# A change to a kernel

A Trainium2 kernel in raw Bass. Each change is traced through the code before it is run; then its result is given, and at the end why.

## The inputs

The reference program's inputs, by name, type and shape:

~~~text
x: float32 [32, 112, 256]
ctx_1024: float32 [32, 375, 256]
g_xattn: float32 [1]
g_ffn: float32 [1]
L0_xattn_Wq: float32 [64, 256]
L0_xattn_bq: float32 [64]
L0_xattn_Wk: float32 [64, 256]
L0_xattn_bk: float32 [64]
L0_xattn_Wv: float32 [256, 256]
L0_xattn_bv: float32 [256]
L0_ffn_Wr: float32 [256, 8]
L0_ffn_norm_w: float32 [8, 256]
L0_ffn_Wg: float32 [8, 256, 512]
L0_ffn_Wu: float32 [8, 256, 512]
L0_ffn_Wd: float32 [8, 512, 256]
L0_ffn_f_norm: float32 [256]
L0_ffn_fWg: float32 [256, 128]
L0_ffn_fWu: float32 [256, 128]
L0_ffn_fWd: float32 [128, 256]
~~~

## The kernel

This version passes the check below. Parts that the changes do not touch are left out, as marked.

~~~python
import numpy as np
import concourse.bass as bass
from concourse import mybir
from contextlib import ExitStack
F32 = mybir.dt.float32
F32R = mybir.dt.float32r
I32 = mybir.dt.int32
U32 = mybir.dt.uint32
ALU = mybir.AluOpType
ACT = mybir.ActivationFunctionType
AX = mybir.AxisListType
B, S, H, C = 32, 112, 256, 375
KC = C // 3
QK = 64
E, F, FB = 8, 512, 128
E2 = E + 2
CAP = 1024
N = B * S
G = 4
UNIT = 256
COLS = E * CAP // 128
FCOLS = 32
TABLE = COLS + FCOLS
UNITS = 48
PAY = 272
W_FB, W_INV, W_NONE = H + E, H + E + 1, H + E + 2
DUMMY = UNIT
LN_EPS, RMS_EPS = 1e-5, 1e-6
class Chain:
    def __init__(self, engine, sem):
        self.engine, self.sem, self.n = engine, sem, 0
    def put(self, ins):
        ins.then_inc(self.sem, 1)
        self.n += 1
    def link(self, ins):
        self.put(ins)
        self.engine.wait_ge(self.sem, self.n)
    def wait(self):
        self.engine.wait_ge(self.sem, self.n)
    def restart(self):
        if self.n:
            self.engine.wait_ge(self.sem, self.n)
            self.engine.sem_clear(self.sem)
            self.n = 0
def settle(engine, sem):
    engine.sem_inc(sem, 1)
class Counts:
    def __init__(self, engine, j):
        self.engine, self.j, self.kept = engine, j, {}
# ... lines 50 to 55 left out
    def wait(self, sem, a, c):
        v = self(a, c)
        if not isinstance(v, int) or v > 0:
            self.engine.wait_ge(sem, v)
def build(nc, x, ctx_rows, g2, wqT, bq, wkT, bk, wvT, bv, wr, norms, wg, wu, wd, fwg, fwu, fwd, out):
    stack = ExitStack()
    with stack:
        def sb(name, shape, dt=F32):
            return stack.enter_context(nc.sbuf_tensor(name, shape, dt))
        def sem(name):
            return stack.enter_context(nc.semaphore(name))
        payload = nc.dram_tensor("payload", [N, PAY], F32).ap()
        ident = sb("ident", [128, 128])
        before = sb("before", [S, S])
        ones = sb("ones", [128, 128])
# ... lines 71 to 73 left out
        iota_f = sb("iota_f", [128, 128])
        rev8 = sb("rev8", [S, E])
        ids = sb("ids", [S, G])
        ids_i = sb("ids_i", [S, G], I32)
# ... lines 78 to 85 stand in the diff
        wk_sb = sb("wk_sb", [128, 2, QK])
        wv_sb = sb("wv_sb", [128, 2, H])
        wr_sb = sb("wr_sb", [128, 2, E])
        bq_sb = sb("bq_sb", [QK, 1])
        bk_sb = sb("bk_sb", [QK, 1])
        bv_sb = sb("bv_sb", [S, H])
        norms_sb = sb("norms_sb", [128, E + 1, 2])
        x_sb = sb("x_sb", [S, 4, H])
        ctx_sb = sb("ctx_sb", [KC, 4, 3, H])
        stat1 = sb("stat1", [S, 2, 6])
        mv1 = sb("mv1", [S, 2, 2])
        arg1 = sb("arg1", [S, 2, 1])
        rs1 = sb("rs1", [S, 2, 1])
        y_sb = sb("y_sb", [S, 2, H])
        yT = sb("yT", [128, 2, S])
        ctxT = sb("ctxT", [128, 2, C])
        kpT = sb("kpT", [QK, C])
        qpT = sb("qpT", [QK, S])
        z_sb = sb("z_sb", [KC, 2, 3, S])
        avT = sb("avT", [128, 2, S])
        xb = sb("xb", [S, 2, H])
        x1 = sb("x1", [S, 2, H])
        stat2 = sb("stat2", [S, 2, 6])
        mv2 = sb("mv2", [S, 2, 2])
        arg3 = sb("arg3", [S, 2, 3])
# ... lines 111 to 116 stand in the diff
        inv_g = sb("inv_g", [S, G])
        m12 = sb("m12", [S, 2, G])
        eq = sb("eq", [S, G, E])
        rest = sb("rest", [S, G, E])
        mi3 = sb("mi3", [S, G, 3])
        oh = sb("oh", [S, G, 2, E])
        cnt = sb("cnt", [S, G, E], F32R)
        cnt2 = sb("cnt2", [S, G, E2], F32R)
        carry = sb("carry", [S, E2], F32R)
        carry2 = sb("carry2", [S, E2], F32R)
# ... lines 127 to 132 stand in the diff
        pm = sb("pm", [S, G, 2, E])
        pos = sb("pos", [S, G, 2])
        drop = sb("drop", [S, G, 2])
        ovf = sb("ovf", [S, G])
        keep = sb("keep", [S, G])
        cpos = sb("cpos", [S, G, 3])
# ... lines 139 to 142 left out
        hot_lo = sb("hot_lo", [S, G * 3, 128], F32R)
        hot_col = sb("hot_col", [S, G * 3, TABLE], F32R)
        table = sb("table", [128, TABLE])
# ... lines 146 to 166 left out
        hg = [sb(f"hg{s}", [128, PAY]) for s in range(2)]
        w_now = sb("w_now", [128, 2])
        wi_now = sb("wi_now", [128, 2])
        norm_now = sb("norm_now", [128, 2])
        hw = sb("hw", [128, 2, H])
# ... lines 172 to 174 left out
        yo = sb("yo", [128, 2, H])
        bank = [stack.enter_context(nc.psum_tensor(f"bank{i}", [128, 512], F32)) for i in range(8)]
        ps_c0, ps_c1 = bank[0], bank[1]
        ps_q, ps_k, ps_s, ps_v, ps_o, ps_r = bank[2:8]
        r_logit = ps_r[0:S, 0:E]
        r_pos = ps_r[0:S, 32:32 + G * E].rearrange("p (g e) -> p g e", e=E)
        r_pos2 = ps_r[0:S, 64:64 + G * E2].rearrange("p (g e) -> p g e", e=E2)
        r_tab = ps_r[:, 128:128 + TABLE]
# ... lines 183 to 189 stand in the diff
        s = {n: sem(n) for n in names}
        x_in = [sem(f"x_in{i}") for i in range(4)]
        ctx_in = [sem(f"ctx_in{i}") for i in range(4)]
        h_out = [sem(f"h_out{i}") for i in range(2)]
        base_out = [sem(f"base_out{i}") for i in range(2)]
        hg_in = [sem(f"hg_in{i}") for i in range(2)]
        added = [sem(f"added{i}") for i in range(2)]
        gate_ps = [sem(f"gate_ps{i}") for i in range(4)]
        up_ps = [sem(f"up_ps{i}") for i in range(4)]
        gel_ok = [sem(f"gel_ok{i}") for i in range(4)]
# ... lines 200 to 206 stand in the diff
                body(j)
            for j in range(loop[1], last):
                body(j)
        def there(j, k, off):
            return not isinstance(j, int) or 0 <= G * j + k + off < B
        def group_there(j, off):
            return not isinstance(j, int) or 0 <= j + off <= LAST
        block = stack.enter_context(nc.Block())
        @block.sync
        def _(sp):
            with nc.allow_non_contiguous_dma(reason="small constants"):
                sp.dma_start(gates[:], g2.rearrange("(o a) -> o a", o=1).to_broadcast([128, 2])).then_inc(s["const_in"], 16)
                sp.dma_start(bq_sb[:], bq.rearrange("(p o) -> p o", o=1)).then_inc(s["const_in"], 16)
                sp.dma_start(bk_sb[:], bk.rearrange("(p o) -> p o", o=1)).then_inc(s["const_in"], 16)
# ... lines 221 to 238 stand in the diff
                sp.dma_start(wg_sb[q][:], wg[e].rearrange("(k p) f -> p k f", p=128)).then_inc(w_in, 16)
                sp.dma_start(wu_sb[q][:], wu[e].rearrange("(k p) f -> p k f", p=128)).then_inc(w_in, 16)
                sp.dma_start(wd_sb[q][:], wd[e].rearrange("(k p) d -> p k d", p=128)).then_inc(w_in, 16)
            def steps(j):
# ... lines 243 to 250 stand in the diff
                        n.wait(s["h_ok"], 4, k)
# ... lines 252 to 261 stand in the diff
            expert_weights(0, 0, s["w_in0"])
            expert_weights(1, 1, s["w_in1"])
            sp.dma_start(fwg_sb[:], fwg.rearrange("(k p) f -> p k f", p=128)).then_inc(s["fw_in"], 16)
            sp.dma_start(fwu_sb[:], fwu.rearrange("(k p) f -> p k f", p=128)).then_inc(s["fw_in"], 16)
            sp.dma_start(fwd_sb[:], fwd.rearrange("(k p) d -> p k d", p=128)).then_inc(s["fw_in"], 16)
            groups(sp, steps, first=2)
            with sp.Fori(1, E // 2) as i:
                for q in range(2):
                    sp.wait_ge(s["exp_done"], sp.snap(2 * i + (q - 1)))
                    for buf, src, kk in ((wg_sb, wg, 2), (wu_sb, wu, 2), (wd_sb, wd, 4)):
                        sp.dma_start(buf[q][:], src[bass.ds(2 * i + q, 1)].rearrange("o (k p) f -> p (o k) f", p=128)).then_inc(s[f"w_in{q}"], 16)
            for p in range(2):
                sp.wait_ge(base_out[p], 16 * B // 2)
        @block.gpsimd
        def _(pool):
            own = Chain(pool, s["pool_own"])
            gp = nc.gpsimd
            own.put(gp.memset(ones[:], 1.0))
# ... lines 280 to 288 stand in the diff
            own.put(gp.memset(cnt2[:].bitcast(F32), 0.0))
            own.put(gp.memset(carry[:].bitcast(F32), 0.0))
            own.put(gp.memset(carry2[:].bitcast(F32), 0.0))
            own.link(gp.memset(zeros[:], 0.0))
            own.put(gp.affine_select(out=ident[:], in_=ones[:], compare_op=ALU.is_equal, fill=0.0, base=0,
                                     pattern=[[-1, 128]], channel_multiplier=1))
            own.link(gp.affine_select(out=before[:], in_=ones[0:S, 0:S], compare_op=ALU.is_gt, fill=0.0, base=0,
                                      pattern=[[1, S]], channel_multiplier=-1))
# ... lines 297 to 337 stand in the diff
            pool.wait_ge(s["ext_out"], 16 * (B // G))
            pool.wait_ge(s["fill_out"], 16)
            for p in range(2):
                pool.wait_ge(h_out[p], 16 * B // 2)
                pool.wait_ge(base_out[p], 16 * B // 2)
            def gather(col):
                own.link(gp.tensor_copy(gidx_now[:], gidx[:, bass.ds(col, 2)]))
                for i in range(2):
                    gp.indirect_dma_start(out=hg[i][:], out_offset=None, in_=payload,
                                          in_offset=bass.IndirectOffsetOnAxis(ap=gidx_now[:, i:i + 1], axis=0)).then_inc(hg_in[i], 16)
# ... lines 348 to 351 left out
            with pool.Fori(0, n_units) as g:
# ... lines 353 to 355 left out
                g1 = pool.snap(g + 1)
# ... lines 357 to 359 left out
                pool.wait_ge(s["gT_ps"], g1)
                pool.wait_ge(s["hw_ok"], g1)
                gather(nxt)
                pool.wait_ge(s["yo_ok"], pool.snap(g + 2))
                settle(pool, s["settled"])
                for i in range(2):
                    gp.indirect_dma_start(out=out, out_offset=bass.IndirectOffsetOnAxis(ap=sidx_now[:, i:i + 1], axis=0),
                                          in_=yo[:, i, :], in_offset=None, compute_op=ALU.add).then_inc(added[i], 16)
# ... lines 368 to 374 left out
        def _(act_e):
            sc = nc.scalar
            act_e.wait_ge(s["const_in"], 16 * N_CONST)
            sc.activation(tg[:], gates[:], ACT.Tanh).then_inc(s["c_tanh"], 1)
            act_e.wait_ge(s["c_tanh"], 1)
            sc.activation(wv_sb[:], wv_sb[:], ACT.Copy, scale=tg[:, 0:1]).then_inc(s["c_tanh"], 1)
# ... lines 381 to 424 stand in the diff
                        act_e.wait_ge(act_ok[f - 2], g1)
                    sc.activation(gel[:, f % 2, :], bank[1 + f % 2][:, 0:UNIT], ACT.Gelu).then_inc(gel_ok[f], 1)
            n_exp = act_e.value_load(cum_i[0:1, E:E + 1], min_val=E, max_val=UNITS - 2)
            with act_e.Fori(0, n_exp) as g:
                unit(g, 4)
            n_all = act_e.value_load(cum_i[0:1, E + 1:E + 2], min_val=E + 1, max_val=UNITS - 1)
            with act_e.Fori(n_exp, n_all) as g:
                unit(g, 1)
        @block.vector
        def _(dve):
            own = Chain(dve, s["dve_own"])
            v = nc.vector
            dve.sem_inc(s["yo_ok"], 1)
# ... lines 438 to 448 left out
            def stats1(n, k, off):
                slot, p = (k + off) % 4, (k + off) % 2
                n.wait(x_in[slot], 16, 16 * ((k + off) // 4 + 1))
                own.link(v.bn_stats(stat1[:, p, :], x_sb[:, slot, :]))
                v.bn_aggr(mv1[:, p, :], stat1[:, p, :]).then_inc(s["st1"], 1)
            def normal1(n, k, off):
                slot, p = (k + off) % 4, (k + off) % 2
                n.wait(s["rs1_ok"], 4, k + off + 1)
                v.tensor_scalar(y_sb[:, p, :], x_sb[:, slot, :], mv1[:, p, 0:1], rs1[:, p, :],
                                ALU.subtract, ALU.mult).then_inc(s["y_ok"], 1)
            def ctx_half(n, k, off):
                n.wait(s["c0_ps"], 4, k + off + 1)
                v.tensor_copy(ctxT[:, 0, :], ps_c0[:, 0:C]).then_inc(s["c0_ok"], 1)
            def top2():
# ... lines 463 to 479 left out
                v.tensor_tensor(cnt[:], oh[:, :, 0, :], oh[:, :, 1, :], ALU.add).then_inc(s["top_ok"], 1)
# ... lines 481 to 483 left out
            def one_pos(n, src, psem, rsem, dst):
                n.wait(s[psem], 1, 0)
                v.tensor_tensor(pm[:], oh[:], src.unsqueeze(2).to_broadcast([S, G, 2, E]), ALU.mult).then_inc(s[rsem], 1)
                n.wait(s[rsem], 1, 0)
                own.link(v.tensor_reduce(out=dst, in_=pm[:], axis=AX.X, op=ALU.add))
            def overflow(n):
                own.link(v.tensor_scalar(drop[:], pos[:], float(CAP), None, ALU.is_ge))
                own.link(v.tensor_reduce(out=ovf[:], in_=drop[:], axis=AX.X, op=ALU.max))
                own.link(v.tensor_scalar(keep[:], ovf[:], -1.0, 1.0, ALU.mult, ALU.add))
                own.put(v.tensor_copy(cnt2[:, :, E:E + 1], ovf[:].unsqueeze(2)))
                v.tensor_tensor(cnt2[:, :, 0:E], cnt[:].bitcast(F32), keep[:].unsqueeze(2).to_broadcast([S, G, E]),
                                ALU.mult).then_inc(s["cnt2_ok"], 1)
                own.wait()
                n.wait(s["cnt2_ok"], 1, 0)
            def slots(n):
                own.put(v.tensor_scalar(pen[:, :, 0:2], ovf[:].unsqueeze(2).to_broadcast([S, G, 2]), 16384.0, float(E * CAP), ALU.mult, ALU.add))
                own.put(v.tensor_scalar(pen[:, :, 2:3], keep[:].unsqueeze(2), 16384.0, float(E * CAP), ALU.mult, ALU.add))
                own.link(v.scalar_tensor_tensor(cpos[:], mi3[:], -float(CAP), cpos[:], ALU.mult, ALU.add))
                own.link(v.tensor_tensor(slot_i[:].rearrange("p (g c) -> p g c", c=3), cpos[:], pen[:], ALU.add))
                own.put(v.tensor_single_scalar(lc_i[:, 0, :], slot_i[:], 127, ALU.bitwise_and))
# ... lines 504 to 509 stand in the diff
                own.link(v.reciprocal(den[:, 1, :], den[:, 0, :]))
                own.link(v.tensor_scalar(den[:, 0, :], den[:, 1, :], tg[0:S, 1:2], None, ALU.mult))
                v.tensor_tensor(extra[:, :, 0:E], wnum[:], den[:, 0, :].unsqueeze(2).to_broadcast([S, G, E]),
                                ALU.mult).then_inc(s["wd_ok"], 1)
            def hots(n):
                for i in range(G * 3):
                    own.put(v.tensor_scalar(hot_lo[:, i, :], iota_f[0:S, :], lc[:, 0, i:i + 1], None, ALU.is_equal))
                    ins = v.tensor_scalar(hot_col[:, i, :], iota_f[0:S, 0:TABLE], lc[:, 1, i:i + 1], ids[:, i // 3:i // 3 + 1],
                                          ALU.is_equal, ALU.mult)
                    if i < G * 3 - 1:
                        own.put(ins)
# ... lines 521 to 530 stand in the diff
                        own.link(v.scalar_tensor_tensor(xb[:, p, :], bv_sb[:], ps_o[0:S, H:H + 1], x_sb[:, slot, :], ALU.mult, ALU.add))
                        n.wait(s["base_ok"], 4, k - 2)
                        v.tensor_tensor(x1[:, p, :], ps_o[0:S, 0:H], xb[:, p, :], ALU.add).then_inc(s["x1_ok"], 1)
# ... lines 534 to 574 stand in the diff
            n = Counts(dve, 0)
            stats1(n, -2, 2)
# ... lines 577 to 587 stand in the diff
            own.link(v.tensor_tensor(empty[:].rearrange("p (u c) -> p u c", c=2), empty[:].rearrange("p (u c) -> p u c", c=2),
                                     dummy_f[:].unsqueeze(1).to_broadcast([128, TABLE // 2, 2]), ALU.mult))
            own.put(v.scalar_tensor_tensor(sidx[:], table[:], -1.0, empty[:], ALU.add, ALU.add))
            dve.wait_ge(s["tot_ps"], 1)
            own.link(v.tensor_scalar(tot_i[:], r_tot[0:1, 0:E + 1], float(UNIT - 1), None, ALU.add))
# ... lines 593 to 602 left out
            own.link(v.tensor_tensor(ucol3[:], ucol3[:], step8[:].unsqueeze(1).to_broadcast([1, UNITS, E]), ALU.mult))
            own.link(v.tensor_reduce(out=ucol_f[:], in_=ucol3[:], axis=AX.X, op=ALU.add))
            own.link(v.scalar_tensor_tensor(ucol[:], iota_f[0:1, 0:UNITS], 2.0, ucol_f[:], ALU.mult, ALU.add))
            own.restart()
            dve.sem_inc(s["plan_ok"], 1)
            def unit(g, e, ft):
                res = W_INV if ft > 1 else W_NONE
                g1 = dve.snap(g + 1)
                g16 = dve.snap(g * 16 + 16)
                for i in range(2):
                    dve.wait_ge(hg_in[i], g16)
                    own.put(v.tensor_copy(w_now[:, i:i + 1], hg[i][:, bass.ds(e + H, 1)]))
                own.wait()
                own.put(v.tensor_tensor(wi_now[:, 0:1], w_now[:, 0:1], hg[0][:, res:res + 1], ALU.mult))
                v.tensor_tensor(wi_now[:, 1:2], w_now[:, 1:2], hg[1][:, res:res + 1], ALU.mult).then_inc(s["wi_ok"], 1)
                dve.wait_ge(s["gT_ps"], g1)
                own.put(v.tensor_scalar(hgT[:, 0, :], bank[0][:, 0:UNIT], norm_now[:, 0:1], None, ALU.mult))
                own.wait()
                v.tensor_scalar(hgT[:, 1, :], bank[0][:, UNIT:2 * UNIT], norm_now[:, 1:2], None, ALU.mult).then_inc(s["gT_ok"], 1)
                for f in range(ft):
                    dve.wait_ge(gel_ok[f], g1)
                    dve.wait_ge(up_ps[f], g1)
                    v.tensor_tensor(act[:, f, :], gel[:, f % 2, :], bank[3 + f % 2][:, 0:UNIT], ALU.mult).then_inc(act_ok[f], 1)
                dve.wait_ge(s["yo_free"], g1)
                dve.wait_ge(s["hw_ok"], g1)
                dve.wait_ge(s["dn_ps"], g1)
                own.put(v.scalar_tensor_tensor(yo[:, 0, :], bank[5][:, 0:H], w_now[:, 0:1], hw[:, 0, :], ALU.mult, ALU.add))
                own.wait()
                v.scalar_tensor_tensor(yo[:, 1, :], bank[6][:, 0:H], w_now[:, 1:2], hw[:, 1, :], ALU.mult, ALU.add).then_inc(s["yo_ok"], 1)
                dve.wait_ge(s["yo_ok"], dve.snap(g + 2))
                settle(dve, s["settled"])
# ... lines 634 to 648 left out
        def _(pe):
            t = nc.tensor
            def mm(o, l, r, first, last):
# ... lines 652 to 668 stand in the diff
                n.wait(s["c1_ok"], 4, c)
                n.wait(s["kp_ok"], 4, c - 1)
                for h in range(2):
                    last = mm(ps_k[0:QK, 0:C], wk_sb[:, h, :], ctxT[:, h, :], h == 0, h == 1)
                last.then_inc(s["kp_ps"], 1)
                n.wait(s["yT_ok"], 4, c)
                for h in range(2):
                    last = mm(ps_q[0:QK, 2 * S:3 * S], wq_sb[:, h, :], yT[:, h, :], h == 0, h == 1)
                last.then_inc(s["qp_ps"], 1)
            def ranks(n, dst, counts, total, n_e, ok, ps):
                n.wait(s[ok], 1, 0)
                mm(dst, before_r[:], counts[:], True, False)
# ... lines 681 to 689 stand in the diff
                        n.wait(s["z_ok"], 4, k)
# ... lines 691 to 707 stand in the diff
                        n.wait(s["hT_ok"], 4, k - 1)
                        for h in range(2):
                            for i in range(3):
# ... lines 711 to 758 stand in the diff
            def unit(g, ft, wgt):
                g1 = pe.snap(g + 1)
                g16 = pe.snap(g * 16 + 16)
                gw, uw, dw = wgt
                for i in range(2):
                    pe.wait_ge(hg_in[i], g16)
                    for h in range(2):
                        last = t.transpose(bank[0][:, h * UNIT + i * 128:h * UNIT + (i + 1) * 128],
                                           hg[i][:, h * 128:(h + 1) * 128], ident[:])
                last.then_inc(s["gT_ps"], 1)
                pe.wait_ge(s["gT_ok"], g1)
                for f in range(ft):
                    if f >= 2:
                        pe.wait_ge(act_ok[f - 2], g1)
                    for w, bk_, done in ((gw, bank[1 + f % 2], gate_ps[f]), (uw, bank[3 + f % 2], up_ps[f])):
                        for h in range(2):
                            last = mm(bk_[:, 0:UNIT], w[:, h, f * 128:(f + 1) * 128], hgT[:, h, :], h == 0, h == 1)
                        last.then_inc(done, 1)
                pe.wait_ge(s["yo_ok"], g1)
                order = [(f, i) for f in range(max(ft - 1, 0)) for i in range(2)] + [(ft - 1, i) for i in range(2)]
                for f, i in order:
                    pe.wait_ge(act_ok[f], g1)
                    last = mm(bank[5 + i][:, 0:H], act[:, f, i * 128:(i + 1) * 128], dw[:, f, :], f == 0, f == ft - 1)
                last.then_inc(s["dn_ps"], 1)
# ... lines 783 to 821 left out
~~~

## The check

Each version is built for the chip and then run in the instruction-level simulator with its race detector on. The run must end, and the outputs must be finite and agree with the reference within bounds. A version can fail by a data race, a semaphore race, a deadlock, NaN or inf, wrong values, a read of memory that it has not written, or a refusal by the build. The simulator fills memory that was never written with NaN and refuses most reads of bytes that still belong to an earlier tile.

## Change 1, to the kernel above

~~~diff
--- before.py
+++ after.py
@@ -78,8 +78,7 @@
         dummy_i = sb("dummy_i", [128, 2], I32)
         dummy_f = sb("dummy_f", [128, 2])
         zeros = sb("zeros", [128, 2 * H])
-        exp_base = sb("exp_base", [S, G * E])
-        exp3 = sb("exp3", [S, 3])
+        exph = sb("exph", [S, 1])
         gates = sb("gates", [128, 2])
         tg = sb("tg", [128, 2])
         wq_sb = sb("wq_sb", [128, 2, QK])
@@ -111,6 +110,8 @@
         rs3 = sb("rs3", [S, 2, 3])
         ab = sb("ab", [S, 2, 3])
         h_sb = sb("h_sb", [S, 2, H])
+        zs = sb("zs", [KC, S])
+        inv_t = sb("inv_t", [S, 2, 1])
         base = sb("base", [S, 2, H])
         hT = sb("hT", [128, 2, S])
         logit = sb("logit", [S, G, E])
@@ -127,6 +128,7 @@
         csum = sb("csum", [S, E2])
         expo = sb("expo", [S, G * E])
         ex = sb("ex", [S, G * E])
+        sg = sb("sg", [S, 2, G * E])
         den = sb("den", [S, 2, G])
         wnum = sb("wnum", [S, G, E])
         extra = sb("extra", [S, G, PAY - H])
@@ -183,7 +185,7 @@
         r_tot = ps_r[:, 256:256 + E + 2]
         names = ("const_in wts_in w_aff c_gp c_dve c_tanh dve_own act_own pool_own "
                  "st1 rs1_ok y_ok yT_ps c0_ps c1_ps yT_ok c0_ok c1_ok kp_ps qp_ps kp_ok qp_ok s_ps z_ok "
-                 "av_ps av_ok o_ps x1_ok st2 rs3_ok h_ok base_ok hT_ps hT_ok lg_ps lg_ok "
+                 "av_ps av_ok o_ps x1_ok st2 rs3_ok h_ok base_ok zs_ok inv_ok inv_rd hT_ps hT_ok lg_ps lg_ok "
                  "top_ok ex_ok pos_ps pos_rd cnt2_ok pos2_ps pos2_rd wd_ok hot_ok tab_ps tab_ok ext_out "
                  "tot_ps plan_ok fill_out w_in0 w_in1 fw_in exp_done gT_ps gT_ok wi_ok hw_ok yo_ok yo_free "
                  "dn_ps settled").split()
@@ -200,7 +202,7 @@
         act_ok = [sem(f"act_ok{i}") for i in range(4)]
         LAST = B // G - 1
         N_CONST = 9
-        def groups(engine, body, first=0, loop=(2, 7), last=LAST + 2):
+        def groups(engine, body, first=0, loop=(2, 7), last=LAST + 3):
             for j in range(first, loop[0]):
                 body(j)
             with engine.Fori(loop[0], loop[1]) as j:
@@ -221,18 +223,22 @@
                 sp.dma_start(bv_sb[:], bv.rearrange("(o a) -> o a", o=1).to_broadcast([S, H])).then_inc(s["const_in"], 16)
                 sp.dma_start(norms_sb[:], norms).then_inc(s["const_in"], 16)
             sp.dma_start(wv_sb[:], wvT.rearrange("(k p) d -> p k d", p=128)).then_inc(s["const_in"], 16)
-            def load(sp_row, ctx_row, slot):
-                sp.dma_start(x_sb[:, slot, :], x[bass.ds(sp_row, S), :]).then_inc(x_in[slot], 16)
+            def load_x(row, slot):
+                sp.dma_start(x_sb[:, slot, :], x[bass.ds(row, S), :]).then_inc(x_in[slot], 16)
+            def load_ctx(ctx_row, slot):
                 sp.dma_start(ctx_sb[0:S, slot],
                              ctx_rows[bass.ds(ctx_row, 3 * S), :].rearrange("(p c) d -> p c d", c=3)).then_inc(ctx_in[slot], 16)
                 sp.dma_start(ctx_sb[S:KC, slot],
                              ctx_rows[bass.ds(ctx_row + 3 * S, C - 3 * S), :].rearrange("(p c) d -> p c d", c=3)).then_inc(ctx_in[slot], 16)
-            load(0, 0, 0)
+            load_x(0, 0)
+            load_ctx(0, 0)
             sp.dma_start(wq_sb[:], wqT.rearrange("(k p) d -> p k d", p=128)).then_inc(s["const_in"], 16)
             sp.dma_start(wk_sb[:], wkT.rearrange("(k p) d -> p k d", p=128)).then_inc(s["const_in"], 16)
             sp.dma_start(wr_sb[:], wr.rearrange("(k p) d -> p k d", p=128)).then_inc(s["const_in"], 16)
-            load(S, C, 1)
-            load(2 * S, 2 * C, 2)
+            load_x(S, 1)
+            load_ctx(C, 1)
+            load_x(2 * S, 2)
+            load_ctx(2 * C, 2)
             sp.wait_ge(s["c_gp"], 1)
             sp.dma_start(out[N:N + DUMMY, :].rearrange("(p c) d -> p (c d)", c=2), zeros[:]).then_inc(s["fill_out"], 16)
             def expert_weights(e, q, w_in):
@@ -243,8 +249,10 @@
                 n = Counts(sp, j)
                 for k in range(4):
                     if there(j, k, 3):
+                        n.wait(s["av_ps"], 4, k)
+                        load_ctx(G * C * j + (k + 3) * C, (k + 3) % 4)
                         n.wait(s["x1_ok"], 4, k)
-                        load(G * S * j + (k + 3) * S, G * C * j + (k + 3) * C, (k + 3) % 4)
+                        load_x(G * S * j + (k + 3) * S, (k + 3) % 4)
                     if there(j, k, -1):
                         row = G * S * j + (k - 1) * S
                         p = (k - 1) % 2
@@ -252,10 +260,10 @@
                         sp.dma_start(payload[bass.ds(row, S), 0:H], h_sb[:, p, :]).then_inc(h_out[p], 16)
                         n.wait(s["base_ok"], 4, k)
                         sp.dma_start(out[bass.ds(row, S), :], base[:, p, :]).then_inc(base_out[p], 16)
-                    if k == 3 and group_there(j, -1):
-                        n.wait(s["wd_ok"], 1, 0)
+                    if k == 0 and group_there(j, -2):
+                        n.wait(s["wd_ok"], 1, -1)
                         with nc.allow_non_contiguous_dma(reason="64 B of weights per token"):
-                            sp.dma_start(payload[bass.ds(G * S * (j - 1), G * S), H:PAY].rearrange("(g p) c -> p g c", g=G),
+                            sp.dma_start(payload[bass.ds(G * S * (j - 2), G * S), H:PAY].rearrange("(g p) c -> p g c", g=G),
                                          extra[:]).then_inc(s["ext_out"], 16)
             for j in range(0, 2):
                 steps(j)
@@ -280,9 +288,7 @@
             own.put(gp.iota(iota_i[:], [[1, 128]], 0, 0))
             own.put(gp.iota(ids_i[:], [[S, G]], 1, 1))
             own.put(gp.iota(dummy_i[:], [[128, 2]], N + 1, 1))
-            own.put(gp.memset(exp_base[:], float(np.e)))
-            own.put(gp.memset(exp3[:, 0:2], -0.5))
-            own.put(gp.memset(exp3[:, 2:3], 0.5))
+            own.put(gp.memset(exph[:], -0.5))
             own.put(gp.memset(mi3[:], 0.0))
             own.put(gp.memset(extra[:], 0.0))
             own.put(gp.memset(table[:], 0.0))
@@ -297,41 +303,43 @@
             pool.sem_inc(s["c_gp"], 1)
             pool.sem_inc(s["yo_free"], 1)
             pool.wait_ge(s["c_tanh"], 3)
-            def steps(j, only=range(4)):
+            def steps(j):
                 n = Counts(pool, j)
-                for k in only:
-                    if there(j, k, -1):
-                        p = (k - 1) % 2
-                        n.wait(s["st2"], 4, k)
-                        settle(pool, s["settled"])
-                        own.put(gp.tensor_scalar(arg3[:, p, 0:1], mv2[:, p, 1:2], 1.0 + RMS_EPS, RMS_EPS * LN_EPS, ALU.mult, ALU.add))
-                        own.put(gp.tensor_scalar(arg3[:, p, 2:3], mv2[:, p, 1:2], 1.0 + RMS_EPS, RMS_EPS * LN_EPS, ALU.mult, ALU.add))
-                        own.link(gp.tensor_scalar(arg3[:, p, 1:2], mv2[:, p, 1:2], 1.0, LN_EPS, ALU.mult, ALU.add))
-                        gp.tensor_tensor(rs3[:, p, :], arg3[:, p, :], exp3[:], ALU.pow).then_inc(s["rs3_ok"], 1)
+                for k in range(4):
                     if there(j, k, 2):
                         p = k % 2
                         n.wait(s["st1"], 4, k + 3)
                         settle(pool, s["settled"])
                         own.link(gp.tensor_scalar(arg1[:, p, :], mv1[:, p, 1:2], 1.0, LN_EPS, ALU.mult, ALU.add))
-                        gp.tensor_tensor(rs1[:, p, :], arg1[:, p, :], exp3[:, 0:1], ALU.pow).then_inc(s["rs1_ok"], 1)
+                        gp.tensor_tensor(rs1[:, p, :], arg1[:, p, :], exph[:], ALU.pow).then_inc(s["rs1_ok"], 1)
+                    if there(j, k, 0):
+                        n.wait(s["z_ok"], 4, k + 1)
+                        n.wait(s["o_ps"], 4, k)
+                        own.link(gp.tensor_tensor(zs[:], z_sb[:, k % 2, 0, :], z_sb[:, k % 2, 1, :], ALU.add))
+                        gp.tensor_tensor(zs[:], zs[:], z_sb[:, k % 2, 2, :], ALU.add).then_inc(s["zs_ok"], 1)
                     if there(j, k, -1):
                         p = (k - 1) % 2
+                        n.wait(s["st2"], 4, k)
+                        settle(pool, s["settled"])
+                        own.link(gp.tensor_scalar(arg3[:, p, 0:1], mv2[:, p, 1:2], 1.0 + RMS_EPS, RMS_EPS * LN_EPS, ALU.mult, ALU.add))
+                        gp.tensor_tensor(rs3[:, p, 0:1], arg3[:, p, 0:1], exph[:], ALU.pow).then_inc(s["rs3_ok"], 1)
+                        own.link(gp.tensor_scalar(arg3[:, p, 1:2], mv2[:, p, 1:2], 1.0, LN_EPS, ALU.mult, ALU.add))
+                        own.link(gp.tensor_tensor(rs3[:, p, 1:2], arg3[:, p, 1:2], exph[:], ALU.pow))
                         n.wait(s["rs3_ok"], 4, k)
-                        own.put(gp.tensor_tensor(inv_g[:, (k - 1) % 4:(k - 1) % 4 + 1], rs3[:, p, 1:2], rs3[:, p, 2:3], ALU.mult))
-                        own.put(gp.tensor_scalar(ab[:, p, 0:1], rs3[:, p, 1:2], tg[0:S, 1:2], 1.0, ALU.mult, ALU.add))
-                        own.link(gp.tensor_tensor(ab[:, p, 2:3], mv2[:, p, 0:1], rs3[:, p, 1:2], ALU.mult))
+                        own.put(gp.tensor_tensor(rs3[:, p, 2:3], arg3[:, p, 0:1], rs3[:, p, 0:1], ALU.mult))
+                        own.put(gp.tensor_tensor(ab[:, p, 2:3], mv2[:, p, 0:1], rs3[:, p, 1:2], ALU.mult))
+                        own.link(gp.tensor_scalar(ab[:, p, 0:1], rs3[:, p, 1:2], tg[0:S, 1:2], 1.0, ALU.mult, ALU.add))
                         own.link(gp.tensor_scalar(ab[:, p, 1:2], ab[:, p, 2:3], tg[0:S, 1:2], -1.0, ALU.mult, ALU.mult))
+                        n.wait(s["inv_rd"], 4, k - 2)
+                        gp.tensor_tensor(inv_t[:, p, :], rs3[:, p, 1:2], rs3[:, p, 2:3], ALU.mult).then_inc(s["inv_ok"], 1)
                         n.wait(base_out[p], 32, 16 * ((k - 1) // 2))
                         settle(pool, s["settled"])
                         gp.tensor_scalar(base[:, p, :], x1[:, p, :], ab[:, p, 0:1], ab[:, p, 1:2], ALU.mult, ALU.add).then_inc(s["base_ok"], 1)
-                    if k == 0 and group_there(j, -1):
-                        n.wait(s["top_ok"], 1, 0)
-                        gp.tensor_tensor(ex[:], exp_base[:], expo[:], ALU.pow).then_inc(s["ex_ok"], 1)
                 own.restart()
             for t in range(2):
                 pool.wait_ge(s["st1"], t + 1)
                 own.link(gp.tensor_scalar(arg1[:, t, :], mv1[:, t, 1:2], 1.0, LN_EPS, ALU.mult, ALU.add))
-                gp.tensor_tensor(rs1[:, t, :], arg1[:, t, :], exp3[:, 0:1], ALU.pow).then_inc(s["rs1_ok"], 1)
+                gp.tensor_tensor(rs1[:, t, :], arg1[:, t, :], exph[:], ALU.pow).then_inc(s["rs1_ok"], 1)
             own.restart()
             groups(pool, steps)
             pool.wait_ge(s["plan_ok"], 1)
@@ -381,44 +389,46 @@
             sc.activation(bv_sb[:], bv_sb[:], ACT.Copy, scale=tg[0:S, 0:1]).then_inc(s["c_tanh"], 1)
             def head(n, k, off):
                 c = k + off + 1
+                n.wait(s["c1_ps"], 4, c)
+                sc.activation(ctxT[:, 1, :], ps_c1[:, 0:C], ACT.Copy).then_inc(s["c1_ok"], 1)
                 n.wait(s["yT_ps"], 4, c)
                 sc.activation(yT[:], ps_q[:, 0:2 * S].rearrange("p (k q) -> p k q", k=2), ACT.Copy).then_inc(s["yT_ok"], 1)
-                n.wait(s["c1_ps"], 4, c)
-                sc.activation(ctxT[:, 1, :], ps_c1[:, 0:C], ACT.Copy).then_inc(s["c1_ok"], 1)
             def proj(n, k, off):
                 c = k + off + 1
                 n.wait(s["kp_ps"], 4, c)
                 sc.activation(kpT[:], ps_k[0:QK, 0:C], ACT.Identity, bias=bk_sb[:]).then_inc(s["kp_ok"], 1)
                 n.wait(s["qp_ps"], 4, c)
                 sc.activation(qpT[:], ps_q[0:QK, 2 * S:3 * S], ACT.Identity, bias=bq_sb[:]).then_inc(s["qp_ok"], 1)
-            def steps(j, only=range(4)):
+            def steps(j):
                 n = Counts(act_e, j)
-                for k in only:
+                for k in range(4):
                     if there(j, k, 0):
                         n.wait(s["s_ps"], 4, k + 1)
+                        n.wait(s["zs_ok"], 4, k - 1)
                         sc.activation(z_sb[:, k % 2], ps_s[0:KC, 0:3 * S].rearrange("p (c q) -> p c q", c=3),
                                       ACT.Sigmoid, scale=1.0 / float(np.sqrt(QK))).then_inc(s["z_ok"], 1)
-                    if there(j, k, 1):
-                        head(n, k, 1)
+                    if there(j, k, -2):
+                        n.wait(s["hT_ps"], 4, k - 1)
+                        sc.activation(hT[:], ps_v[:, 2 * S:4 * S].rearrange("p (k q) -> p k q", k=2), ACT.Copy).then_inc(s["hT_ok"], 1)
+                    if k == 2 and group_there(j, -1):
+                        n.wait(s["top_ok"], 1, 0)
+                        sc.activation(sg[:, 0, :], expo[:], ACT.Sigmoid)
+                        sc.activation(sg[:, 1, :], expo[:], ACT.Sigmoid, scale=-1.0).then_inc(s["ex_ok"], 1)
                     if there(j, k, 0):
                         n.wait(s["av_ps"], 4, k + 1)
                         sc.activation(avT[:], ps_v[:, 0:2 * S].rearrange("p (k q) -> p k q", k=2), ACT.Copy).then_inc(s["av_ok"], 1)
                     if there(j, k, 1):
                         proj(n, k, 1)
-                    if there(j, k, -1):
-                        n.wait(s["hT_ps"], 4, k)
-                        sc.activation(hT[:], ps_v[:, 2 * S:4 * S].rearrange("p (k q) -> p k q", k=2), ACT.Copy).then_inc(s["hT_ok"], 1)
+                    if there(j, k, 2):
+                        head(n, k, 2)
             n = Counts(act_e, 0)
-            head(n, -1, 1)
+            head(n, -2, 2)
             proj(n, -1, 1)
+            head(n, -1, 2)
             groups(act_e, steps)
             act_e.wait_ge(s["plan_ok"], 1)
             def unit(g, ft):
                 g1 = act_e.snap(g + 1)
-                act_e.wait_ge(s["wi_ok"], g1)
-                act_e.wait_ge(s["yo_ok"], g1)
-                sc.activation(hw[:, 0, :], hg[0][:, 0:H], ACT.Copy, scale=wi_now[:, 0:1])
-                sc.activation(hw[:, 1, :], hg[1][:, 0:H], ACT.Copy, scale=wi_now[:, 1:2]).then_inc(s["hw_ok"], 1)
                 for f in range(ft):
                     act_e.wait_ge(gate_ps[f], g1)
                     if f >= 2:
@@ -504,6 +514,8 @@
                 own.link(v.tensor_single_scalar(lc_i[:, 1, :], slot_i[:], 7, ALU.logical_shift_right))
                 own.link(v.tensor_copy(lc[:], lc_i[:]))
                 n.wait(s["ex_ok"], 1, 0)
+                own.link(v.reciprocal(ex[:], sg[:, 1, :]))
+                own.link(v.tensor_tensor(ex[:], ex[:], sg[:, 0, :], ALU.mult))
                 exv = ex[:].rearrange("p (g e) -> p g e", e=E)
                 own.put(v.tensor_tensor(wnum[:], exv, cnt2[:, :, 0:E].bitcast(F32), ALU.mult))
                 own.link(v.tensor_reduce(out=den[:, 0, :], in_=exv, axis=AX.X, op=ALU.add))
@@ -521,10 +533,12 @@
                     else:
                         ins.then_inc(s["hot_ok"], 1)
                 own.wait()
-                n.wait(s["hot_ok"], 1, 0)
-            def steps(j, only=range(4)):
+                n.wait(s["hot_ok"], 1, -1)
+            def steps(j):
                 n = Counts(dve, j)
-                for k in only:
+                for k in range(4):
+                    if there(j, k, 2):
+                        stats1(n, k, 2)
                     if there(j, k, -1):
                         p, slot = (k - 1) % 2, (k - 1) % 4
                         n.wait(s["o_ps"], 4, k)
@@ -534,41 +548,42 @@
                         n.wait(s["x1_ok"], 4, k)
                         own.link(v.bn_stats(stat2[:, p, :], x1[:, p, :]))
                         v.bn_aggr(mv2[:, p, :], stat2[:, p, :]).then_inc(s["st2"], 1)
-                    if there(j, k, 1):
-                        ctx_half(n, k, 1)
+                    if k == 1 and group_there(j, -2):
+                        n.wait(s["tab_ps"], 1, -1)
+                        v.tensor_tensor(table[:], table[:], r_tab, ALU.add).then_inc(s["tab_ok"], 1)
+                    if k == 2 and group_there(j, -1):
+                        one_pos(n, r_pos, "pos_ps", "pos_rd", pos[:])
+                        overflow(n)
+                    if k == 3 and group_there(j, -1):
+                        n.wait(s["pos2_ps"], 1, 0)
+                        own.put(v.tensor_copy(cpos[:, :, 2:3], r_pos2[:, :, E:E + 1]))
+                        one_pos(n, r_pos2[:, :, 0:E], "pos2_ps", "pos2_rd", cpos[:, :, 0:2])
                     if there(j, k, 2):
-                        stats1(n, k, 2)
+                        normal1(n, k, 2)
                     if there(j, k, -1):
                         n.wait(s["rs3_ok"], 4, k)
                         n.wait(h_out[p], 32, 16 * ((k - 1) // 2))
                         v.tensor_scalar(h_sb[:, p, :], x1[:, p, :], mv2[:, p, 0:1], rs3[:, p, 0:1],
                                         ALU.subtract, ALU.mult).then_inc(s["h_ok"], 1)
-                    if k == 0 and group_there(j, -2):
-                        n.wait(s["tab_ps"], 1, -1)
-                        v.tensor_tensor(table[:], table[:], r_tab, ALU.add).then_inc(s["tab_ok"], 1)
-                    if k == 1 and group_there(j, -1):
-                        one_pos(n, r_pos, "pos_ps", "pos_rd", pos[:])
                     if k == 2 and group_there(j, -1):
-                        n.wait(s["pos2_ps"], 1, 0)
-                        own.put(v.tensor_copy(cpos[:, :, 2:3], r_pos2[:, :, E:E + 1]))
-                        one_pos(n, r_pos2[:, :, 0:E], "pos2_ps", "pos2_rd", cpos[:, :, 0:2])
-                    if there(j, k, 2):
-                        normal1(n, k, 2)
-                    if k == 1 and group_there(j, -1):
-                        overflow(n)
                         carry_on(carry, cnt, E, None, n)
-                    if k == 2 and group_there(j, -1):
+                    if k == 3 and group_there(j, -1):
                         slots(n)
                         carry_on(carry2, cnt2, E2, None, n)
-                    if k == 3 and group_there(j, -1):
+                    if k == 0 and group_there(j, -2):
                         hots(n)
                         own.link(v.tensor_scalar(ids[:], ids[:], float(G * S), None, ALU.add))
-                    if there(j, k, -1):
-                        n.wait(s["lg_ps"], 4, k)
-                        v.tensor_copy(logit[:, (k - 1) % 4, :], r_logit).then_inc(s["lg_ok"], 1)
-                    if k == 0 and group_there(j, -1):
-                        n.wait(s["lg_ok"], 4, k)
-                        n.wait(s["base_ok"], 4, k)
+                    if there(j, k, -2):
+                        p = k % 2
+                        n.wait(s["inv_ok"], 4, k - 1)
+                        v.tensor_copy(inv_g[:, (k - 2) % 4:(k - 2) % 4 + 1], inv_t[:, p, :]).then_inc(s["inv_rd"], 1)
+                        n.wait(s["lg_ps"], 4, k - 1)
+                        v.tensor_copy(logit[:, (k - 2) % 4, :], r_logit).then_inc(s["lg_ok"], 1)
+                    if there(j, k, 2):
+                        ctx_half(n, k, 2)
+                    if k == 1 and group_there(j, -1):
+                        n.wait(s["lg_ok"], 4, k - 1)
+                        n.wait(s["inv_rd"], 4, k - 1)
                         n.wait(s["ext_out"], 16, -16)
                         top2()
                 own.restart()
@@ -577,11 +592,10 @@
             stats1(n, -1, 2)
             normal1(n, -2, 2)
             normal1(n, -1, 2)
-            ctx_half(n, -1, 1)
+            ctx_half(n, -2, 2)
+            ctx_half(n, -1, 2)
             own.restart()
             groups(dve, steps)
-            dve.wait_ge(s["tab_ps"], B // G)
-            v.tensor_tensor(table[:], table[:], r_tab, ALU.add).then_inc(s["tab_ok"], 1)
             dve.wait_ge(s["tab_ok"], B // G)
             own.put(v.tensor_scalar(gidx[:], table[:], 1.0, -1.0, ALU.max, ALU.add))
             own.link(v.tensor_scalar(empty[:], table[:], 0.0, None, ALU.is_equal))
@@ -652,17 +666,17 @@
                 return t.matmul(o, l, r, start=first, stop=last)
             def transposes(n, k, off):
                 slot, p, c = (k + off) % 4, (k + off) % 2, k + off + 1
-                n.wait(s["y_ok"], 4, c)
-                n.wait(s["qp_ok"], 4, c - 1)
-                for h in range(2):
-                    last = t.transpose(ps_q[:, h * S:(h + 1) * S], y_sb[:, p, h * 128:(h + 1) * 128], ident[0:S, 0:S])
-                last.then_inc(s["yT_ps"], 1)
                 n.wait(ctx_in[slot], 32, 32 * ((k + off) // 4 + 1))
                 for h, bk_ in enumerate((ps_c0, ps_c1)):
                     n.wait(s[f"c{h}_ok"], 4, c - 1)
                     for i in range(3):
                         last = t.transpose(bk_[:, i * KC:(i + 1) * KC], ctx_sb[:, slot, i, h * 128:(h + 1) * 128], ident[0:KC, 0:KC])
                     last.then_inc(s[f"c{h}_ps"], 1)
+                n.wait(s["y_ok"], 4, c)
+                n.wait(s["qp_ok"], 4, c - 1)
+                for h in range(2):
+                    last = t.transpose(ps_q[:, h * S:(h + 1) * S], y_sb[:, p, h * 128:(h + 1) * 128], ident[0:S, 0:S])
+                last.then_inc(s["yT_ps"], 1)
             def projections(n, k, off):
                 c = k + off + 1
                 n.wait(s["c0_ok"], 4, c)
@@ -681,9 +695,9 @@
                 for i in range(G - 1):
                     mm(dst[:, i + 1:G, :], ones_r[:, 0:S], counts[:, i, :].unsqueeze(1).to_broadcast([S, G - 1 - i, n_e]), False, False)
                 mm(dst, ones_r[:, 0:S], total[:, 0:n_e].unsqueeze(1).to_broadcast([S, G, n_e]), False, True).then_inc(s[ps], 1)
-            def steps(j, only=range(4)):
+            def steps(j):
                 n = Counts(pe, j)
-                for k in only:
+                for k in range(4):
                     if there(j, k, 0):
                         n.wait(s["kp_ok"], 4, k + 1)
                         n.wait(s["qp_ok"], 4, k + 1)
@@ -691,17 +705,21 @@
                         for i in range(3):
                             last = mm(ps_s[0:KC, i * S:(i + 1) * S], kpT[:, i * KC:(i + 1) * KC], qpT[:], True, True)
                         last.then_inc(s["s_ps"], 1)
+                    if there(j, k, -2):
+                        p = k % 2
+                        n.wait(s["h_ok"], 4, k - 1)
+                        n.wait(s["av_ok"], 4, k if there(j, k, -1) else k - 1)
+                        for h in range(2):
+                            last = t.transpose(ps_v[:, (2 + h) * S:(3 + h) * S], h_sb[:, p, h * 128:(h + 1) * 128], ident[0:S, 0:S])
+                        last.then_inc(s["hT_ps"], 1)
                     if there(j, k, -1):
                         p = (k - 1) % 2
                         n.wait(s["av_ok"], 4, k)
                         n.wait(s["x1_ok"], 4, k - 1)
                         for h in range(2):
                             mm(ps_o[0:S, 0:H], avT[:, h, :], wv_sb[:, h, :], h == 0, h == 1)
-                        for i in range(3):
-                            last = mm(ps_o[0:S, H:H + 1], z_sb[:, p, i, :], ones[0:KC, 0:1], i == 0, i == 2)
-                        last.then_inc(s["o_ps"], 1)
-                    if there(j, k, 1):
-                        transposes(n, k, 1)
+                        n.wait(s["zs_ok"], 4, k)
+                        mm(ps_o[0:S, H:H + 1], zs[:], ones[0:KC, 0:1], True, True).then_inc(s["o_ps"], 1)
                     if there(j, k, 0):
                         slot = k % 4
                         n.wait(s["z_ok"], 4, k + 1)
@@ -711,48 +729,40 @@
                                 last = mm(ps_v[:, h * S:(h + 1) * S], ctx_sb[:, slot, i, h * 128:(h + 1) * 128],
                                           z_sb[:, k % 2, i, :], i == 0, i == 2)
                         last.then_inc(s["av_ps"], 1)
-                    if k < 3 and group_there(j, -2 if k == 0 else -1):
-                        n.wait(s["lg_ok"], 4, min(k - 1, 0 if isinstance(j, int) and j > LAST else 9))
-                    if k == 0 and group_there(j, -2):
+                    if k > 0 and group_there(j, -2 if k == 1 else -1):
+                        n.wait(s["lg_ok"], 4, min(k - 2, 0 if isinstance(j, int) and j > LAST else 9))
+                    if k == 1 and group_there(j, -2):
                         n.wait(s["hot_ok"], 1, -1)
                         for i in range(3 * G):
                             last = mm(r_tab, hot_lo[:, i, :], hot_col[:, i, :], i == 0, i == 3 * G - 1)
                         last.then_inc(s["tab_ps"], 1)
-                    if k == 1 and group_there(j, -1):
+                    if k == 2 and group_there(j, -1):
                         ranks(n, r_pos, cnt, carry, E, "top_ok", "pos_ps")
-                    if k == 2 and group_there(j, -1):
+                    if k == 3 and group_there(j, -1):
                         ranks(n, r_pos2, cnt2, carry2, E2, "cnt2_ok", "pos2_ps")
                     if there(j, k, 1):
                         projections(n, k, 1)
-                    if there(j, k, -1):
-                        p = (k - 1) % 2
-                        n.wait(s["h_ok"], 4, k)
-                        if there(j, k, 0):
-                            n.wait(s["av_ok"], 4, k + 1)
-                        for h in range(2):
-                            last = t.transpose(ps_v[:, (2 + h) * S:(3 + h) * S], h_sb[:, p, h * 128:(h + 1) * 128], ident[0:S, 0:S])
-                        last.then_inc(s["hT_ps"], 1)
-                        n.wait(s["hT_ok"], 4, k)
-                        n.wait(s["lg_ok"], 4, k - 1)
-                        if k == 0 and group_there(j, -2):
+                    if there(j, k, -2):
+                        n.wait(s["hT_ok"], 4, k - 1)
+                        n.wait(s["lg_ok"], 4, k - 2)
+                        if k == 1 and group_there(j, -2):
                             n.wait(s["tab_ok"], 1, -1)
-                        if k == 1 and group_there(j, -1):
+                        if k == 2 and group_there(j, -1):
                             n.wait(s["pos_rd"], 1, 0)
-                        if k == 2 and group_there(j, -1):
+                        if k == 3 and group_there(j, -1):
                             n.wait(s["pos2_rd"], 1, 0)
                         for h in range(2):
                             last = mm(r_logit, hT[:, h, :], wr_sb[:, h, :], h == 0, h == 1)
                         last.then_inc(s["lg_ps"], 1)
+                    if there(j, k, 2):
+                        transposes(n, k, 2)
             pe.wait_ge(s["c_dve"], 1)
             pe.wait_ge(s["c_tanh"], 3)
             n = Counts(pe, 0)
-            transposes(n, -1, 1)
+            transposes(n, -2, 2)
             projections(n, -1, 1)
+            transposes(n, -1, 2)
             groups(pe, steps)
-            pe.wait_ge(s["hot_ok"], B // G)
-            for i in range(3 * G):
-                last = mm(r_tab, hot_lo[:, i, :], hot_col[:, i, :], i == 0, i == 3 * G - 1)
-            last.then_inc(s["tab_ps"], 1)
             pe.wait_ge(s["tab_ok"], B // G)
             mm(r_tot[:, 0:E + 1], ones[0:S, :], carry2[:, 0:E + 1].bitcast(F32), True, True).then_inc(s["tot_ps"], 1)
             pe.wait_ge(s["plan_ok"], 1)
~~~

### Trace

1. Hunks in order.
 - `exp_base`, `exp3` go; `exph [S,1]` comes.
 - `zs`, `inv_t`, `sg` are added in SBUF; semaphores `zs_ok inv_ok inv_rd` are added.
 - `groups` default `last=LAST + 3`.
 - SP: `load` splits into `load_x`/`load_ctx`; the weight DMA moves to k == 0 of group j-2.
 - Pool: memset of `exph`; `steps` reordered, `zs` sums, `rs3`/`inv_t` rebuilt, `ex` pow removed.
 - ACT: `head` order and offset, `sg` sigmoids, `hT` for token k-2; in `unit` the `wi_ok`/`yo_ok` waits and both `hw` writes with `hw_ok` go.
 - DVE: `ex` from `sg`; tail work one step later; `inv_g` copy; epilogue table add removed.
 - PE: `transposes` at offset 2, one-matmul row sum from `zs`, `hT`/logits at offset -2, tail at k = 1, 2, 3; epilogue table matmuls removed.

2. New names. `exph` is memset among the Pool constants that replace `exp3`, and the same engine reads it. `zs` is written whole [KC,S] before `zs_ok`. `inv_t` is written by Pool before `inv_ok`, then copied by DVE. `sg` has both halves written before `ex_ok`, since ACT is strict FIFO and the second activation carries the increment. Operands are SBUF for Pool throughout, so the Trainium skill's ban on GpSimd with PSUM is kept. Growth is about 1.5 KiB per partition, partly offset by the removals.

3. `zs` reuse. Could Pool overwrite `zs` for token k while PE reads token k-1? Pool has `n.wait(s["o_ps"], 4, k)`, and token k-1's matmul makes o_ps 4j+k, so this closes. PE's `n.wait(s["zs_ok"], 4, k)` covers token k-1. `z_sb[:, k%2]` is rewritten by ACT after `zs_ok` 4j+k-1, which covers Pool's reads of token k-2. PE's av read of k-2 was seen through ACT's earlier `av_ps` wait.

4. ps_v. PE transposes h of token k-2 into columns 2S:4S after `av_ok` 4j+k, so ACT has finished avT of token k-1. Then av(k) writes 0:2S; the retained `n.wait(s["hT_ok"], 4, k - 1)` is exactly token k-2's count, so ACT no longer reads the bank. At j=8, k=1 the conditional gives 32, the final `av_ok`. No bank collision here.

5. ps_q, ps_c0, ps_c1. `transposes(n, k, 2)` waits `qp_ok` 4j+k+2, so token k+1's q is read; its yT was read before `projections`. ctx banks wait `c{h}_ok` c-1. `y_sb[:, k%2]` is rewritten by `normal1(n, k, 2)` after PE read token k: DVE's preceding `ctx_half` for token k+1 waited for c0_ps 4j+k+2, and those transposes follow token k's y transposes on PE. The Trainium skill states that MATMULs complete in program order. For token 2 the prologue's second `ctx_half` gives the same order.

6. Loads. `load_ctx` into slot (k+3)%4 waits `av_ps` 4j+k, the last reader of token k-1. `load_x` waits `x1_ok` 4j+k. Both close.

7. `inv_t`, `h_sb`, `hT`. Pool waits `inv_rd` 4j+k-2, which covers the copy of token k-3 with the same parity. `h_sb` for k-1 follows DVE's wait on logits of k-3, after PE's transpose of that h. `hT` is written after `hT_ps` of k-2, behind logits k-3 on PE. `mv2` for token k+1 follows DVE's `inv_ok` wait for token k-1, raised after Pool's reads.

8. Middle trip j=4, progress. PE k=1 needs `lg_ok` 15, the copy of token 14 at DVE j=4, k=0. k=2 needs 16, the copy of token 15 at k=1, followed by top2 and `top_ok`. k=3 needs 17 plus `cnt2_ok` from overflow at k=2. Logits at k=1,2,3 wait `tab_ok`, `pos_rd`, `pos2_rd`, which DVE raises before it needs those logits. ACT's sigmoids at k=2 follow top2 at k=1. No cycle.

9. Group data. `extra` of group j-2 is sent at j, k=0 after `wd_ok` j-1; top2 at j, k=1 waits `ext_out` 16(j-1). `lc` from slots at k=3 feeds hots at the next j, k=0; the wait `hot_ok` j-1 matches. `ex` = sigmoid(x)/sigmoid(-x) equals exp(x), with a link between the reciprocal and the product.

10. Last trips. B/G = 8, so LAST = 7 and `last` = 10: j = 7, 8, 9 run after the loop. j=9 is new. At j=9, k=1, `group_there(9, -2)` tests 7 <= 7 and is true. PE meets
 `n.wait(s["lg_ok"], 4, min(k - 2, 0 if isinstance(j, int) and j > LAST else 9))`.
 The constant is min(-1, 0) = -1, so the target is 4·9 - 1 = 35.

11. Can `lg_ok` reach 35? Its only printed increment is DVE's logit copy under `there(j, k, -2)`. Tokens 0 to 31 give 32; the last are at j=8, k=1. At j=9, k=0 the token would be 34, not below 32. The body of `Counts.__call__` is left out, but the printed `a, c` use has every wait as a·j + c: the printed clamp to 0 for j > LAST gives 32 at j=8, k=2 and 3, where 33 would otherwise come at k=3. In the old version j stopped at 8, where the table wait was 31. The clamp covers one trip past LAST, not two.

12. Consequence. PE stops before the table matmuls of group 7. DVE at j=9, k=1 waits `tab_ps` 8, and `tab_ps` has only 7. `plan_ok` is never raised, so Pool and ACT stop there as well. The other j=9 waits, `hot_ok` 8 and `wd_ok` 8, can be met.

13. The expert phase. The removed ACT lines were the printed writer of `hw` and the increment of `hw_ok`. Pool still has `pool.wait_ge(s["hw_ok"], g1)` and DVE `dve.wait_ge(s["hw_ok"], g1)`; with g=0 both need 1. The diff adds no `hw_ok` increment and no write of `hw`. Some Pool lines there are left out, but the change does not touch them. On the printed lines this is a second hang, after the first.

14. Ranking. The attention phase showed no unordered access. The first fault is PE's wait for 35 on a semaphore that ends at 32, certain on every schedule; the missing `hw_ok` would stop the run later in the same way. The forecast is a hang at the last group's table step.

Verdict before the run: it deadlocks (chance of passing: 3 in 100).

### Result

The version deadlocked.

~~~text
DeadlockException: Deadlock detected!
simulate(): machine quiescent with 6 timeline(s) still parked — deadlock:
  The program has branches, so an instruction said to be still to come may never run.
  Core 0: PE is stuck at I-3430 (EventSemaphore, just before kernel.py:666): lg_ok (Sem138) is 32 and must be >= 35. Everything found on this core that adds to it has run; DVE I-2180 (TensorCopy, kernel.py:581) is the last in program order.
  Core 0: DVE is stuck at I-2297 (TensorTensor, kernel.py:553): tab_ps (Sem148) is 7 and must be >= 8. PE I-3442 (Matmult, kernel.py:666) would add 1, but comes 12 instructions after I-3430, where PE is stuck.
  Core 0: SP is stuck at I-3714 (FusedRegOps, just before kernel.py:280): exp_done (Sem157) is 0 and must be >= 1. PE I-3542 (Drain, just before kernel.py:795) would add 1, but comes 61 instructions after I-3430, where PE is stuck; 1 more instruction would add to it.
  Core 0: ACT is stuck at I-1344 (TensorLoad, kernel.py:437): plan_ok (Sem152) is 0 and must be >= 1. DVE I-2346 (ISA, kernel.py:43) would add 1, but comes 26 instructions after I-2297, where DVE is stuck.
  Core 0: PL is stuck at I-945 (EventSemaphore, just before kernel.py:356): plan_ok (Sem152) is 0 and must be >= 1. DVE I-2346 (ISA, kernel.py:43) would add 1, but comes 26 instructions after I-2297, where DVE is stuck.
~~~

## Trying a fix

Steps 10 to 12 found it: PE's line asks `lg_ok` for 4·9 - 1 = 35 against its 32, and DVE's line shows `tab_ps` at 7 of 8. Step 13's missing `hw` and `hw_ok` lie beyond the message and are mended too.

~~~diff
--- before.py
+++ after.py
@@ -430,4 +430,8 @@
             def unit(g, ft):
                 g1 = act_e.snap(g + 1)
+                act_e.wait_ge(s["wi_ok"], g1)
+                act_e.wait_ge(s["yo_ok"], g1)
+                sc.activation(hw[:, 0, :], hg[0][:, 0:H], ACT.Copy, scale=wi_now[:, 0:1])
+                sc.activation(hw[:, 1, :], hg[1][:, 0:H], ACT.Copy, scale=wi_now[:, 1:2]).then_inc(s["hw_ok"], 1)
                 for f in range(ft):
                     act_e.wait_ge(gate_ps[f], g1)
@@ -731,5 +735,5 @@
                         last.then_inc(s["av_ps"], 1)
                     if k > 0 and group_there(j, -2 if k == 1 else -1):
-                        n.wait(s["lg_ok"], 4, min(k - 2, 0 if isinstance(j, int) and j > LAST else 9))
+                        n.wait(s["lg_ok"], 4, min(k - 2, G * (LAST + 1 - j) if isinstance(j, int) and j > LAST else 9))
                     if k == 1 and group_there(j, -2):
                         n.wait(s["hot_ok"], 1, -1)
~~~

The constant becomes 0 at j=8 and -4 at j=9, so the target at j=9, k=1 is 32, which `lg_ok` reaches; `hot_ok` and `tab_ok` then order group 7's table. The restored ACT lines write `hw` and raise `hw_ok` once a unit, as in the passing version. No SBUF is added. The remaining risk is a race or wrong value that the hang hid, since nothing after the table step has yet run. Chance of passing: 85 in 100.

The patched version passed the check.

The run confirms the two hunks together: the program ends within the bounds and without a reported race; it was not run on a chip. The second hunk lowers the awaited count to 32, which the 32 `lg_ok` increments reach; it adds no order, since PE already waits for 32 at j = 8, k = 2. No run tested the `hw` hunk alone. It takes back one part of the change, the removal of the `hw` copies from ACT.

## Why change 1 failed

A wait must not ask for more than its semaphore can ever get, and DVE raises `lg_ok` once for each of the B = 32 tokens. Before the change the last trip was j = 8, so a clamp of the constant to 0 was enough: 4·8 is already that total. `last=LAST + 3` added a trip in which the term 4·j alone exceeds it.

The second fault has the same root rule: each awaited count needs a producer. The removed ACT lines were the printed writer of `hw` and raised `hw_ok` once a unit for the waits that Pool and DVE kept.

Both rules come from the code's own counts. A chip would hang too, since PE's wait is unsatisfiable there; the Trainium skill on debugging hangs names unsatisfiable semaphore waits as a cause.

The trace in hindsight. The forecast was right; steps 10, 11 and 12 decided it. A clause of step 2 is false, without weight for the verdict: step 2 puts the SBUF growth at "about 1.5 KiB per partition". By their shapes the new tensors take 448 bytes (`zs`), 256 (`sg`), 8 (`inv_t`) and 4 (`exph`), 716 in all, and the removed `exp_base` and `exp3` give back 140. Step 13's `hw_ok` finding rested partly on left-out lines; the patched version agrees with it, but no run reached that hang.

To carry over. When a pipelined loop gains a drain trip, recompute every wait that runs in that trip against the total number of increments, first of all one whose constant was clamped for the old last trip. When a change removes an increment, look for the waits that remain on its semaphore.
